# Conditional expert projection, low-rank update, paged windowed attention and token mixing

A Trainium2 kernel in Tile, and a series of changes to it. Each change is traced through the code, then its result is given.

The kernel pushes 64 sequences of 64 tokens through four conditional layers, as 32 tiles of two sequences each. The first phase runs layers 0 and 1, writes rotated keys and values to `kvd` and the turned queries of tiles 0 to 24 to `qTd`, while the generators `windows()`, `copies()` and `rotation(o)` are advanced a step at a time between tiles. The second phase gathers 320 cache rows per sequence from `kvd`, computes masked softmax attention on TensorE, Vector and Scalar, projects the result and mixes tokens with a per-sequence matrix. Matmul outputs pass through seven `ring` banks in PSUM plus one `pyp` bank. `tc.manual_schedule` names all five engines, so each queue keeps code order, and Tile supplies semaphores and slot releases.

## The inputs

The reference program's inputs, by name, type and shape:

~~~text
x: float32 [64, 64, 512]
itok_B_0_15: int32 [64]
itok_B_0_6: int32 [64]
itok_Bx257_0_4111: int32 [64, 257]
itok_B_37_3939: int32 [64]
itok_B_0_7: int32 [64]
fside_8xS_0: float32 [8, 64]
L0_cond_W: float32 [16, 512, 512]
L0_cond_b: float32 [16, 512]
L1_cond_W: float32 [512, 512]
L1_cond_A: float32 [8, 16, 512]
L1_cond_Bm: float32 [8, 512, 16]
L1_cond_scalings: float32 [8]
L2_cond_Wq: float32 [512, 512]
L2_cond_Wk: float32 [256, 512]
L2_cond_Wv: float32 [256, 512]
L2_cond_Wo: float32 [512, 512]
L2_cond_q_norm_scale: float32 [64]
L2_cond_k_norm_scale: float32 [64]
L2_cond_k_blocks: float32 [4112, 4, 16, 64]
L2_cond_v_blocks: float32 [4112, 4, 16, 64]
L3_cond_weights: float32 [8, 64, 64]
~~~

## The kernel

This version passes the check below.

~~~python
from contextlib import ExitStack
import numpy as np
import concourse.bacc as bacc
import concourse.bass as bass
import concourse.tile as tile
from concourse import mybir
from concourse._compat import with_exitstack
from concourse.bass_utils import run_bass_kernel_spmd
from concourse.masks import make_identity
F32 = mybir.dt.float32
I32 = mybir.dt.int32
AF = mybir.ActivationFunctionType
ALU = mybir.AluOpType
AX = mybir.AxisListType
PSUM = bass.MemoryType.PSUM
DRAM = bass.MemoryType.DRAM
B, T, D = 64, 64, 512
NTOK = B * T
KC = D // 128
E = 16
NA, RANK = 8, 16
H, G, HD = 8, 4, 64
BLOCK, NBLK, WINDOW = 16, 257, 256
HALF = HD // 2
EPS = 1e-6
THETA = 10000.0
SCALE = 256.0 ** -0.5
NSUB = 8
NR = (WINDOW - 1 + T + BLOCK - 1 + BLOCK - 1) // BLOCK
NW = (T + BLOCK - 1 + BLOCK - 1) // BLOCK
NPOS = WINDOW + T
NM = 2 * WINDOW + T
NEG = -1.0e30
JOLD = (WINDOW - 1 + BLOCK - 1) // BLOCK + 1
OLD = B * JOLD * BLOCK
GROUPS = [1, 1, 2] + [4] * 7
NG = len(GROUPS)
T0 = [sum(GROUPS[:g]) for g in range(NG)]
LATE = 8
NT = NTOK // 128
PI = float(np.pi)
def bc(ap, shape):
    return ap.to_broadcast(list(shape))
@with_exitstack
def body(ctx: ExitStack, tc: tile.TileContext, a: dict, out: bass.AP):
    nc = tc.nc
    V, S, P, TE = nc.vector, nc.scalar, nc.gpsimd, nc.tensor
    dram = ctx.enter_context(tc.tile_pool(name="dram", bufs=1, space=DRAM))
    kvd = dram.tile([OLD + NTOK, 2 * G * HD], F32, name="kvd")
    x2d = dram.tile([NTOK, D], F32, name="x2d")
    maskd = dram.tile([128, NM], F32, name="maskd")
    qTd = dram.tile([NT * 128, 2 * 2 * 2 * T], F32, name="qTd")
    ctx.enter_context(tc.manual_schedule(
        engines={getattr(mybir.EngineType, e) for e in ("PE", "DVE", "Activation", "Pool", "SP")}
    ))
    const = ctx.enter_context(tc.tile_pool(name="const", bufs=1))
    ident = const.tile([128, 128], F32, name="ident")
    idxn = const.tile([128, 2, B], I32, name="idxn")
    idxh = const.tile([128, NT], I32, name="idxh")
    tok1 = const.tile([1, 4, B], I32, name="tok1")
    cut = const.tile([1, B], I32, name="cut")
    cidx = const.tile([128, JOLD, BLOCK // 4], I32, name="cidx")
    eye2 = const.tile([128, 64], F32, name="eye2")
    late = ctx.enter_context(tc.tile_pool(name="late", bufs=1))
    wq = late.tile([128, KC, D], F32, name="wq")
    gain = late.tile([128, 2, 2, HALF], F32, name="gain")
    gsw = late.tile([128, 2, 2, HALF], F32, name="gsw")
    epst = late.tile([128, 1], F32, name="epst")
    ring = ctx.enter_context(tc.tile_pool(name="ring", bufs=7, space=PSUM))
    pyp = ctx.enter_context(tc.tile_pool(name="pyp", bufs=1, space=PSUM))
    def bank(name):
        return ring.tile([128, 512], F32, tag="ring", name=name)
    x2s, qrs, trig = {}, {}, {}
    def gains(kind, i, pool, X):
        cg = pool.tile([128, HD], F32, name=f"cg{kind}", bufs=2 if kind else LATE)
        sg = pool.tile([128, HD], F32, name=f"sg{kind}", bufs=2 if kind else LATE)
        for t, gn, tr in ((cg, gain, "cos"), (sg, gsw, "sin")):
            X.tensor_tensor(
                t.rearrange("p (h f) -> p h f", h=2), gn[:, kind],
                bc(trig[tr, i // 8][:, i % 8 : i % 8 + 1, :], [128, 2, HALF]), ALU.mult,
            )
        return cg, sg
    def turned(ps, n, to, pool, X, kind, cg, sg):
        psv = ps[:, : n * HD].rearrange("p (h d) -> p h d", d=HD)
        sq = pool.tile([128, n, HD], F32, name=f"sq{kind}", bufs=2)
        S.activation(sq, psv, AF.Square)
        ss = pool.tile([128, n], F32, name=f"ss{kind}", bufs=2)
        V.tensor_reduce(ss, sq, AX.X, ALU.add)
        S.activation(ss, ss, AF.Sqrt, bias=epst, scale=1.0 / HD)
        yield
        rs = pool.tile([128, n], F32, name=f"rs{kind}")
        V.reciprocal(rs, ss)
        qn = pool.tile([128, n, HD], F32, name=f"qn{kind}", bufs=2)
        V.tensor_tensor(qn, psv, bc(rs[:, :, None], [128, n, HD]), ALU.mult)
        yield
        t2 = sq
        for f in range(2):
            fs, of = slice(f * HALF, (f + 1) * HALF), slice((1 - f) * HALF, (2 - f) * HALF)
            V.tensor_tensor(t2[:, :, fs], qn[:, :, of], bc(sg[:, None, fs], [128, n, HALF]), ALU.mult)
        V.tensor_tensor(qn, qn, bc(cg[:, None, :], [128, n, HD]), ALU.mult)
        X.tensor_tensor(to, qn, t2, ALU.add)
    def product(i, w, name, pool=None):
        ps = pool.tile([128, 512], F32, name="py") if pool else bank(name)
        for c in range(KC):
            TE.matmul(ps, x2s[i][:, c, :], w[:, c, :], start=c == 0, stop=c == KC - 1)
        return ps
    def parts_q(i, pq, X, cs=None):
        qr = late.tile([128, H, HD], F32, name="qr", bufs=2)
        qrs[i] = qr.rearrange("p h d -> p (h d)")
        return turned(pq, H, qr, late, X, 0, *(cs or gains(0, i, late, X)))
    def copies(to, pool, ahead):
        waiting = []
        to = to.rearrange("(p j q r) d -> p j q (r d)", p=128, q=BLOCK // 4, r=2)
        for j in range(JOLD):
            for q in range(BLOCK // 4):
                st = pool.tile([128, 2 * 2 * G * HD], F32, name="st", tag="st")
                P.indirect_dma_start(
                    out=st, out_offset=None, in_=a["kvc"].rearrange("(n r) d -> n (r d)", r=2),
                    in_offset=bass.IndirectOffsetOnAxis(ap=cidx[:, j, q : q + 1], axis=0),
                )
                waiting.append((to[:, j, q], st))
                if len(waiting) > ahead:
                    nc.sync.dma_start(*waiting.pop(0))
                yield
        for w in waiting:
            nc.sync.dma_start(*w)
    def run(parts):
        for _ in parts:
            pass
    def turn_q(i, pool=late):
        qrf = qrs.pop(i)
        pqt = bank("pqt")
        for c in range(KC):
            TE.transpose(pqt[:, c * 128 : (c + 1) * 128], qrf[:, c * 128 : (c + 1) * 128], ident)
        qT = pool.tile([128, 2, 2, 2, T], F32, name="qTs", bufs=2 if pool is late else 4)
        for gp in range(2):
            S.copy(
                qT[:, gp].rearrange("p b h t -> p h b t"),
                pqt[:, gp * 256 : (gp + 1) * 256].rearrange("p (h b t) -> p h b t", h=2, b=2),
            )
        nc.sync.dma_start(
            qTd[i * 128 : (i + 1) * 128, :], qT.rearrange("p g b h t -> p (g b h t)")
        )
    with ExitStack() as pa:
        wp = pa.enter_context(tc.tile_pool(name="wp", bufs=4))
        xp = pa.enter_context(tc.tile_pool(name="xp", bufs=5))
        wk = pa.enter_context(tc.tile_pool(name="wk", bufs=1))
        x1p = pa.enter_context(tc.tile_pool(name="x1p", bufs=8))
        wts = pa.enter_context(tc.tile_pool(name="wts", bufs=1))
        ab = pa.enter_context(tc.tile_pool(name="ab", bufs=2))
        su = pa.enter_context(tc.tile_pool(name="su", bufs=1))
        tt = pa.enter_context(tc.tile_pool(name="tt", bufs=1))
        op = pa.enter_context(tc.tile_pool(name="op", bufs=5))
        nc.sync.dma_start(tok1.rearrange("p k b -> p (k b)"), a["toks"])
        idcol = su.tile([B, 1], I32, name="idcol")
        nc.scalar.dma_start(idcol, a["toks"][:, 0:B].rearrange("o b -> b o"))
        toki = su.tile([128, 4, B], I32, name="toki")
        nc.scalar.dma_start(toki.rearrange("p k b -> p (k b)"), a["toks"].partition_broadcast(128))
        invf = su.tile([128, HALF], F32, name="invf")
        nc.scalar.dma_start(invf, a["invf"].partition_broadcast(128))
        nc.scalar.dma_start(
            gain.rearrange("p k h f -> p (k h f)"), a["gains"].partition_broadcast(128)
        )
        make_identity(nc, ident)
        pidx = su.tile([128, 1], I32, name="pidx")
        P.iota(pidx, pattern=[[0, 1]], base=0, channel_multiplier=1)
        brow = su.tile([B, D], F32, name="brow", tag="valp")
        P.indirect_dma_start(
            out=brow, out_offset=None, in_=a["b0"],
            in_offset=bass.IndirectOffsetOnAxis(ap=idcol[:, 0:1], axis=0),
        )
        xs, w0s, x1s, s0s = {}, {}, {}, {}
        def load_x(i):
            xs[i] = xp.tile([128, KC, 128], F32, name="xt")
            nc.sync.dma_start(xs[i].rearrange("p c t -> p (c t)"), a["xT"][i * 128 : (i + 1) * 128, :])
        def load_w0(i, parts=1, queues=(nc.sync, nc.sync)):
            w0s[i] = []
            for b, queue in zip((2 * i, 2 * i + 1), queues):
                w = wp.tile([128, KC, D], F32, name="w")
                r = queue.value_load(tok1[0:1, 0, b : b + 1], min_val=0, max_val=E - 1)
                for n in range(parts):
                    cs = slice(n * KC // parts, (n + 1) * KC // parts)
                    queue.dma_start(
                        w[:, cs], a["W0"][bass.ds(r, 1)].rearrange("a (c p) o -> p (a c) o", p=128)[:, cs]
                    )
                w0s[i].append(w)
        def load_next(i):
            if i + 2 < NT:
                load_x(i + 2)
                load_w0(i + 2)
        def layer0(i, bias=True):
            p0 = bank("p0")
            for c in range(KC):
                for h in range(2):
                    hs = slice(h * T, (h + 1) * T)
                    TE.matmul(p0[hs, :], xs[i][:, c, hs], w0s[i][h][:, c, :], start=c == 0, stop=c == KC - 1)
            w0s.pop(i)
            s0 = s0s[i] = wk.tile([128, D], F32, name="s0")
            S.copy(s0, p0)
            if bias:
                add_bias(i)
        def add_bias(i):
            x1 = x1s[i] = x1p.tile([128, KC, 128], F32, name="x1")
            for c in range(KC):
                P.tensor_tensor(
                    x1[:, c, :].rearrange("p (b t) -> p b t", t=T),
                    xs[i][:, c, :].rearrange("p (b t) -> p b t", t=T),
                    bc(biasT[:, c, 2 * i : 2 * i + 2, None], [128, 2, T]), ALU.add,
                )
            xs.pop(i)
        def turn0(i):
            x1 = x1s[i]
            s0 = s0s.pop(i)
            pt = bank("pt")
            for c in range(KC):
                TE.transpose(pt[:, c * 128 : (c + 1) * 128], s0[:, c * 128 : (c + 1) * 128], ident)
            V.tensor_tensor(x1, pt.rearrange("p (c t) -> p c t", c=KC), x1, ALU.add)
        w1 = wts.tile([128, KC, D], F32, name="w1")
        wkv = wts.tile([128, KC, D], F32, name="wkv")
        def load_weight(t, name):
            nc.sync.dma_start(t, a[name].rearrange("(c p) f -> p c f", p=128))
        aos, bos = {}, {}
        def load_a(o, qs=range(8)):
            if o not in aos:
                aos[o] = ab.tile([128, 4, 2 * RANK, KC], F32, name="ao")
            ao = aos[o]
            for q in qs:
                b = 8 * o + q
                r = nc.sync.value_load(tok1[0:1, 1, b : b + 1], min_val=0, max_val=NA - 1)
                nc.sync.dma_start(
                    ao[:, q // 2, q % 2 * RANK : (q % 2 + 1) * RANK].rearrange("p r c -> p (r c)"),
                    a["aT"][bass.ds(r, 1)].rearrange("a p f -> p (a f)"),
                )
        def load_b(o):
            bo = ab.tile([128, D + 1], F32, name="bo")
            P.indirect_dma_start(
                out=bo, out_offset=None, in_=a["bmT"],
                in_offset=bass.IndirectOffsetOnAxis(ap=idxb[:, o : o + 1], axis=0),
            )
            bos[o] = bo
        def scale_b(o):
            V.tensor_scalar(bos[o][:, :D], bos[o][:, :D], bos[o][:, D:], None, ALU.mult)
        load_x(0)
        load_w0(0, KC, (nc.sync, nc.scalar))
        load_weight(w1, "w1T")
        load_a(0, range(2))
        load_x(1)
        load_w0(1)
        load_a(0, range(2, 4))
        load_weight(wkv, "wkvT")
        kvi = su.tile([128, 1], I32, name="kvi")
        tabi = su.tile([128, NBLK], I32, name="tabi")
        for h in range(2):
            hs = slice(h * B, (h + 1) * B)
            nc.scalar.dma_start(kvi[hs], a["toks"][:, 3 * B :].rearrange("o b -> b o"))
            nc.scalar.dma_start(tabi[hs], a["tab"])
        pidxf = su.tile([128, 1], F32, name="pidxf")
        V.tensor_copy(pidxf, pidx)
        p64 = su.tile([128, 1], I32, name="p64")
        V.tensor_scalar(p64, pidx, 63, None, ALU.bitwise_and)
        p64f = su.tile([128, 1], F32, name="p64f")
        V.tensor_copy(p64f, p64)
        pos = su.tile([128, NT], F32, name="pos")
        for h in range(2):
            hs = slice(h * 64, (h + 1) * 64)
            V.tensor_scalar(pos[hs], toki[hs, 3, h::2], p64f[hs], None, ALU.add)
        p16 = su.tile([128, 1], I32, name="p16")
        V.tensor_scalar(p16, pidx, 4, None, ALU.logical_shift_right)
        p16f = su.tile([128, 1], F32, name="p16f")
        V.tensor_copy(p16f, p16)
        r16 = su.tile([128, 1], I32, name="r16")
        V.tensor_scalar(r16, pidx, 15, None, ALU.bitwise_and)
        r16f = su.tile([128, 1], F32, name="r16f")
        V.tensor_copy(r16f, r16)
        mine = su.tile([128, 8], F32, name="mine")
        P.iota(mine, pattern=[[1, 8]], base=0, channel_multiplier=0, allow_small_or_imprecise_dtypes=True)
        V.tensor_scalar(mine, mine, p16f, None, ALU.is_equal)
        adf = su.tile([128, 8, 8], F32, name="adf")
        V.tensor_copy(adf.rearrange("p o q -> p (o q)"), toki[:, 1, :])
        V.tensor_tensor(adf, adf, bc(mine[:, None, :], [128, 8, 8]), ALU.mult)
        ado = su.tile([128, 8], F32, name="ado")
        V.tensor_reduce(ado, adf, AX.X, ALU.add)
        idxb = su.tile([128, 8], I32, name="idxb")
        V.tensor_scalar(idxb, ado, float(RANK), r16f, ALU.mult, ALU.add)
        load_b(0)
        own2 = su.tile([128, 2], F32, name="own2")
        odd = su.tile([128, 1], I32, name="odd")
        V.tensor_scalar(odd, p16, 1, None, ALU.bitwise_and)
        V.tensor_copy(own2[:, 1:2], odd)
        V.tensor_scalar(own2[:, 0:1], own2[:, 1:2], -1.0, 1.0, ALU.mult, ALU.add)
        def rotation(o):
            sh = [128, 8, HALF]
            lo, hi = 8 * o, 8 * o + 8
            def tmp(name, dt=F32):
                t = tt.tile([128, NBLK], dt, name=name, tag=name)
                return t[:, : 8 * HALF].rearrange("p (n f) -> p n f", f=HALF)
            ang = tmp("ang")
            V.tensor_tensor(
                ang, bc(pos[:, lo:hi, None], sh), bc(invf[:, None, :], sh), ALU.mult
            )
            C1 = 6.28125
            C2 = 2.0 * np.pi - C1
            for name, turn, shift in (("sin", 0.0, 0.0), ("cos", 0.25, 0.5 * PI)):
                r = trig[name, o] = late.tile(sh, F32, name=name, bufs=2)
                ni = tmp("ni", I32)
                V.tensor_scalar(ni, ang, 1.0 / (2.0 * np.pi), turn, ALU.mult, ALU.add)
                nf = tmp("nf")
                V.tensor_copy(nf, ni)
                V.scalar_tensor_tensor(r, nf, -C1, ang, ALU.mult, ALU.add)
                V.scalar_tensor_tensor(r, nf, -float(C2), r, ALU.mult, ALU.add)
                if shift:
                    V.tensor_scalar(r, r, shift, None, ALU.add)
                yield
                for cmp, edge, by in ((ALU.is_gt, PI, -2.0 * PI), (ALU.is_lt, -PI, 2.0 * PI)):
                    V.tensor_scalar(nf, r, edge, by, cmp, ALU.mult)
                    V.tensor_tensor(r, r, nf, ALU.add)
                V.tensor_scalar(r, r, 3.1415925, -3.1415925, ALU.min, ALU.max)
                yield
                S.activation(r, r, AF.Sin)
        def scalars():
            V.tensor_scalar(gain, gain, 1.0, None, ALU.add)
            V.tensor_scalar(gain[:, 0], gain[:, 0], SCALE, None, ALU.mult)
            V.tensor_scalar(gsw[:, :, 0, :], gain[:, :, 1, :], -1.0, None, ALU.mult)
            V.tensor_copy(gsw[:, :, 1, :], gain[:, :, 0, :])
            V.memset(epst, EPS)
            V.tensor_tensor(eye2, ident[:, :64], ident[:, 64:], ALU.add)
            scale_b(0)
        io = su.tile([128, NBLK], F32, name="io")
        P.iota(io, pattern=[[1, NBLK]], base=0, channel_multiplier=0,
               allow_small_or_imprecise_dtypes=True)
        io16 = su.tile([128, BLOCK], F32, name="io16")
        P.iota(io16, pattern=[[1, BLOCK]], base=0, channel_multiplier=0,
               allow_small_or_imprecise_dtypes=True)
        oldr = su.tile([128, 3, B], F32, name="old")
        P.iota(oldr, pattern=[[0, 3], [JOLD * BLOCK // 2, B]], base=0, channel_multiplier=0,
               allow_small_or_imprecise_dtypes=True)
        half4 = su.tile([128, BLOCK // 4], F32, name="half4")
        for h in range(2):
            P.iota(half4[h * B : (h + 1) * B], pattern=[[1, BLOCK // 4]], base=h * BLOCK // 4, channel_multiplier=0,
                   allow_small_or_imprecise_dtypes=True)
        hb = B // 2
        tb = su.tile([128, hb], F32, name="tb")
        P.iota(tb, pattern=[[T, hb]], base=1, channel_multiplier=0, allow_small_or_imprecise_dtypes=True)
        def windows():
            ipos = su.tile([128, 3], F32, name="ipos")
            V.tensor_copy(ipos[:, 0:1], pidxf)
            V.tensor_scalar(ipos[:, 1:2], pidx, 128.0, None, ALU.add)
            V.tensor_scalar(ipos[:, 2:3], p64f, 256.0, None, ALU.add)
            V.tensor_scalar(cut, tok1[:, 3, :], -1.0, WINDOW - 1.0, ALU.mult, ALU.add)
            V.tensor_scalar(cut, cut, 0.0, None, ALU.max)
            s0 = su.tile([128, 1], I32, name="s0")
            V.tensor_scalar(s0, kvi, -(WINDOW - 1.0), 0.0, ALU.add, ALU.max)
            s1 = su.tile([128, 1], I32, name="s1")
            V.tensor_scalar(s1, s0, 4, None, ALU.arith_shift_right)
            sf = su.tile([128, 1], F32, name="sf")
            V.tensor_copy(sf, s1)
            so = su.tile([128, 1], I32, name="so")
            V.tensor_scalar(so, s0, BLOCK - 1, None, ALU.bitwise_and)
            bits = su.tile([128, 4], I32, name="bits")
            bitf = su.tile([128, 4], F32, name="bitf")
            for k in range(4):
                V.tensor_scalar(
                    bits[:, k : k + 1], so, k, 1, ALU.logical_shift_right, ALU.bitwise_and
                )
            V.tensor_copy(bitf, bits)
            w0 = su.tile([128, 1], I32, name="w0")
            V.tensor_scalar(w0, kvi, 4, None, ALU.arith_shift_right)
            wf = su.tile([128, 1], F32, name="wf")
            V.tensor_copy(wf, w0)
            oi = su.tile([128, 1], I32, name="oi")
            V.tensor_scalar(oi, kvi, BLOCK - 1, None, ALU.bitwise_and)
            stat = su.tile([128, NW + 2], F32, name="stat")
            V.tensor_copy(stat[:, NW : NW + 1], oi)
            V.tensor_copy(stat[:, NW + 1 :], so)
            tabf = tt.tile([128, NBLK], F32, name="tabf", tag="tabf")
            V.tensor_copy(tabf, tabi)
            rel = tt.tile([128, NBLK], F32, name="rel", tag="rel")
            wt = su.tile([128, NR], F32, name="wt")
            pick = tt.tile([128, NBLK], F32, name="pick", tag="pick")
            yield
            for start, n, to in ((sf, NR, wt), (wf, NW, stat)):
                V.tensor_scalar(rel, io, start, None, ALU.subtract)
                for j in range(n):
                    V.scalar_tensor_tensor(
                        pick, rel, float(j), tabf, ALU.is_equal, ALU.mult, accum_out=to[:, j : j + 1]
                    )
                    if j % 5 == 4:
                        yield
            V.scalar_tensor_tensor(
                cidx, bc(wt[:, :JOLD, None], [128, JOLD, BLOCK // 4]), BLOCK / 2.0,
                bc(half4[:, None, :], [128, JOLD, BLOCK // 4]), ALU.mult, ALU.add,
            )
            yield
            ns = NW + 2
            diag = su.tile([B, B, ns], F32, name="diag", tag="big")
            V.tensor_tensor(
                diag, bc(ident[:B, :B, None], [B, B, ns]), bc(stat[:B, None, :], [B, B, ns]), ALU.mult
            )
            ones = su.tile([B, 128], F32, name="ones")
            V.memset(ones, 1.0)
            yield
            yield
            ps = bank("pst")
            TE.matmul(ps[:, : B * ns], ones, diag.rearrange("p b n -> p (b n)"), start=True, stop=True)
            psv = ps[:, : B * ns].rearrange("p (b n) -> p b n", n=ns)
            wo_b = su.tile([128, B], F32, name="wo_b")
            V.tensor_copy(wo_b, psv[:, :, NW + 1])
            nf = NW - 2
            wep = su.tile([128, hb, 2], F32, name="wep")
            wem = su.tile([128, hb, nf], F32, name="wem")
            off = su.tile([128, hb], F32, name="off")
            for h in range(2):
                hs, bs = slice(h * 64, (h + 1) * 64), slice(h * hb, (h + 1) * hb)
                V.tensor_copy(wep[hs], psv[hs, bs, 0 : NW : NW - 1])
                V.tensor_copy(wem[hs], psv[hs, bs, 1 : NW - 1])
                V.tensor_copy(off[hs], psv[hs, bs, NW])
            yield
            V.tensor_tensor(tb, tb, off, ALU.subtract)
            basm = su.tile([128, hb, nf], F32, name="basm")
            for n in range(nf):
                V.tensor_scalar(basm[:, :, n], tb, float(BLOCK * (n + 1)), None, ALU.add)
            yield
            sh = [128, BLOCK, hb]
            valp = su.tile([128, BLOCK, hb, 2], F32, name="valp", tag="valp")
            both = su.tile([128, 2, BLOCK, hb], F32, name="both", tag="big")
            cov, tok = both[:, 0], both[:, 1]
            V.tensor_tensor(cov, bc(io16[:, :, None], sh), bc(off[:, None, :], sh), ALU.is_ge)
            V.tensor_tensor(tok, bc(io16[:, :, None], sh), bc(tb[:, None, :], sh), ALU.add)
            V.tensor_tensor(valp[:, :, :, 0], cov, tok, ALU.mult)
            V.tensor_scalar(cov, cov, -1.0, 1.0, ALU.mult, ALU.add)
            V.scalar_tensor_tensor(
                valp[:, :, :, 1], tok, float(BLOCK * (NW - 1)), cov, ALU.add, ALU.mult
            )
            yield
            own = su.tile([128, NR, BLOCK], F32, name="own")
            wepf = wep.rearrange("p b n -> p (b n)")
            wemf = wem.rearrange("p b n -> p (b n)")
            basf = basm.rearrange("p b n -> p (b n)")
            valf = valp.rearrange("p o b n -> p o (b n)")
            hit = su.tile([128, BLOCK, 2 * hb], F32, name="hit", tag="big")
            for j in range(NR):
                V.scalar_tensor_tensor(
                    hit, bc(wepf[:, None, :], [128, BLOCK, 2 * hb]), wt[:, j : j + 1], valf,
                    ALU.is_equal, ALU.mult,
                )
                V.tensor_reduce(own[:, j, :], hit, AX.X, ALU.max)
                yield
            mid = su.tile([128, NR], F32, name="mid")
            jn = NR // 3
            for j0 in range(0, NR, jn):
                sm = [128, jn, nf * hb]
                hm = hit.rearrange("p o e -> p (o e)")[:, : jn * nf * hb].rearrange("p (j e) -> p j e", j=jn)
                V.tensor_tensor(hm, bc(wt[:, j0 : j0 + jn, None], sm), bc(wemf[:, None, :], sm), ALU.is_equal)
                V.tensor_tensor(hm, hm, bc(basf[:, None, :], sm), ALU.mult)
                V.tensor_reduce(mid[:, j0 : j0 + jn], hm, AX.X, ALU.max)
                yield
            so = [128, NR, BLOCK]
            full = hit.rearrange("p o e -> p (o e)")[:, : NR * BLOCK].rearrange("p (j o) -> p j o", o=BLOCK)
            V.tensor_tensor(full, bc(mid[:, :, None], so), bc(io16[:, None, :], so), ALU.add)
            V.scalar_tensor_tensor(full, bc(mid[:, :, None], so), 0.0, full, ALU.is_gt, ALU.mult)
            V.tensor_tensor(own, own, full, ALU.max)
            own = own.rearrange("p j o -> p (j o)")
            yield
            left = NR * BLOCK
            step = hit.rearrange("p o e -> p (o e)")
            for k in (3, 2, 1, 0):
                by = 1 << k
                left -= by
                V.tensor_tensor(step[:, :left], own[:, by : by + left], own[:, :left], ALU.subtract)
                V.scalar_tensor_tensor(
                    own[:, :left], step[:, :left], bitf[:, k : k + 1], own[:, :left], ALU.mult, ALU.add
                )
                yield
            half2 = su.tile([128, 128], F32, name="half2")
            for h in range(2):
                V.tensor_copy(half2[:, h * 64 : (h + 1) * 64], own[:, 256:NPOS])
            row = su.tile([128, 3, B], I32, name="row")
            for c in range(3):
                V.tensor_scalar(
                    row[:, c, :], wo_b, ipos[:, c : c + 1], JOLD * BLOCK - 1.0, ALU.add, ALU.min
                )
            yield
            part = su.tile([128, 3, B], I32, name="part")
            pfl = su.tile([128, 3, B], F32, name="pfl")
            for ops, by in (
                ((3, 1, ALU.logical_shift_right, ALU.bitwise_and), B * JOLD * BLOCK / 2.0),
                ((4, None, ALU.logical_shift_right), BLOCK / 2.0),
                ((BLOCK // 2 - 1, None, ALU.bitwise_and), 1.0),
            ):
                V.tensor_scalar(part, row, *ops)
                V.tensor_copy(pfl, part)
                V.scalar_tensor_tensor(oldr, pfl, by, oldr, ALU.mult, ALU.add)
            yield
            for c in range(3):
                yield
                po = bank("pow")
                TE.transpose(po[:, :128], own[:, c * 128 : (c + 1) * 128] if c < 2 else half2, ident)
                oh = su.tile([128, B], F32, name="oh")
                om = su.tile([128, B], F32, name="om")
                V.tensor_scalar(om, po[:, B : 2 * B], 0.0, float(hb * T), ALU.is_gt, ALU.mult)
                V.tensor_tensor(om, po[:, B : 2 * B], om, ALU.add)
                V.tensor_tensor(om, po[:, :B], om, ALU.max)
                V.scalar_tensor_tensor(oh, om, 0.0, oldr[:, c, :], ALU.is_equal, ALU.mult)
                V.tensor_tensor(oh, oh, om, ALU.add)
                V.tensor_scalar(om, om, 0.0, OLD - 1.0, ALU.is_gt, ALU.mult)
                if c < 2:
                    V.tensor_tensor(idxn[:, c, :], om, oh, ALU.add)
                else:
                    for h in range(2):
                        hs = slice(h * 64, (h + 1) * 64)
                        V.tensor_tensor(idxh[hs], om[hs, h::2], oh[hs, h::2], ALU.add)
        x2ns = {}
        bg, old, turns, asked, made = windows(), copies(kvd[:OLD], op, 3), {}, [], []
        def layer1(tiles):
            o = tiles[0] // 4
            ps = slice(32 * (tiles[0] % 4), 32 * (tiles[-1] % 4) + 32)
            pxa = bank("pxa")
            for c in range(KC):
                for i in tiles:
                    j = i % 4
                    TE.matmul(
                        pxa[32 * j : 32 * j + 32, :128], aos[o][:, j, :, c], x1s[i][:, c, :],
                        start=c == 0, stop=c == KC - 1,
                    )
            xa = wk.tile([128, 2, T], F32, name="xa", bufs=2)
            V.tensor_tensor(
                xa[ps], pxa[ps, :128].rearrange("p (b t) -> p b t", t=T), bc(own2[ps, :, None], [ps.stop - ps.start, 2, T]),
                ALU.mult,
            )
            if tiles[0] % 4 == 0 and o:
                scale_b(o)
            p1 = {}
            for i in tiles:
                p1[i] = bank("p1")
                for c in range(KC):
                    TE.matmul(p1[i], x1s[i][:, c, :], w1[:, c, :], start=c == 0, stop=False)
                x1s.pop(i)
                if i > 3:
                    next(bg, None)
                    next(old, None)
            for i in tiles:
                js = slice(32 * (i % 4), 32 * (i % 4) + 32)
                TE.matmul(
                    p1[i], xa[js].rearrange("p b t -> p (b t)"), bos[o][js, :D], start=False, stop=True
                )
            for i in tiles:
                x2n = x2ns[i] = wk.tile([128, D], F32, name="x2n", bufs=4)
                S.copy(x2n, p1[i])
                nc.sync.dma_start(x2d[i * 128 : (i + 1) * 128, :], x2n)
        def turn_x2(i):
            x2n, pt = x2ns.pop(i), bank("px2")
            for c in range(KC):
                TE.transpose(pt[:, c * 128 : (c + 1) * 128], x2n[:, c * 128 : (c + 1) * 128], ident)
            x2 = x2s[i] = late.tile([128, KC, 128], F32, name="x2", bufs=LATE)
            S.copy(x2.rearrange("p c t -> p (c t)"), pt)
        def keep_kv(i, pk, X):
            kvn = wk.tile([128, 2 * G * HD], F32, name="kvn", bufs=2)
            to = kvn[:, : G * HD].rearrange("p (h d) -> p h d", d=HD)
            run(turned(pk, G, to, wk, X, 1, *gains(1, i, wk, P)))
            S.copy(kvn[:, G * HD :], pk[:, G * HD :])
            nc.sync.dma_start(kvd[OLD + i * 128 : OLD + (i + 1) * 128], kvn)
        scalars()
        biasT = su.tile([128, KC, B], F32, name="biasT")
        layer0(0, False)
        pb = bank("pb")
        for c in range(KC):
            TE.transpose(pb[:, c * B : (c + 1) * B], brow[:, c * 128 : (c + 1) * 128], ident[:B, :B])
        S.copy(biasT.rearrange("p c b -> p (c b)"), pb[:, : KC * B])
        add_bias(0)
        turn0(0)
        load_next(0)
        load_weight(wq, "wqT")
        load_a(0, range(4, 8))
        for c in range(KC):
            cs = slice(c * 128, (c + 1) * 128)
            V.tensor_tensor(w1[:, c, cs], w1[:, c, cs], ident, ALU.add)
        def far():
            um = su.tile([128, NM], F32, name="um")
            for h in range(2):
                P.iota(um[h * 64 : (h + 1) * 64], pattern=[[1, NM]], base=0, channel_multiplier=-1,
                       allow_small_or_imprecise_dtypes=True)
            V.tensor_scalar(um, um, -0.5 * (WINDOW - 1), None, ALU.add)
            V.tensor_tensor(um, um, um, ALU.mult)
            V.tensor_scalar(um, um, 0.25 * WINDOW * WINDOW, NEG, ALU.is_gt, ALU.mult)
            nc.sync.dma_start(maskd, um)
        tiles = [list(range(t, t + n)) for t, n in zip(T0, GROUPS)]
        def other(i):
            next(bg, None)
            next(bg, None)
            o = (i + 2) // 8
            if 0 < o < NT // 8 and i <= 8 * o + 2:
                next(turns.setdefault(o, rotation(o)), None)
            if i > 3:
                for _ in range(2 - i % 2):
                    next(old, None)
        for g in range(NG - 1):
            layer1(tiles[g])
            if g == 0:
                run(rotation(0))
            elif g == 1:
                far()
            n, m = len(tiles[g]), len(tiles[g + 1])
            for k in range(m):
                i0, i = tiles[g + 1][k], tiles[g][k * n // m] if (k + 1) % (m // n) == 0 else None
                layer0(i0)
                load_next(i0)
                other(i0)
                if i0 % 4 == 1 and i0 // 4 + 1 < NT // 4:
                    load_a(i0 // 4 + 1)
                    load_b(i0 // 4 + 1)
                if i is not None:
                    turn_x2(i)
                q = asked.pop() if asked and i is not None else None
                if q is not None:
                    pq = product(q, wq, "pq")
                turn0(i0)
                if q is not None:
                    run(parts_q(q, pq, P))
                    made.append(q)
                if i is not None:
                    keep_kv(i, product(i, wkv, "pk"), P)
                    if i < NT - LATE:
                        asked.append(i)
                    if len(made) > 1:
                        turn_q(made.pop(0))
        layer1(tiles[-1])
        i = NT - LATE
        run(parts_q(i, product(i, wq, "pq"), P))
        made.append(i)
        cs = {i: gains(0, i, late, P) for i in range(NT - LATE + 1, NT)}
        while len(made) > 1:
            turn_q(made.pop(0))
        for i in tiles[-1]:
            turn_x2(i)
        for i in tiles[-1]:
            keep_kv(i, product(i, wkv, "pk"), V if i == NT - 1 else P)
            next(old, None)
            next(bg, None)
        turn_q(made.pop(0))
        for rest in (bg, old, *turns.values()):
            assert next(rest, "done") == "done"
    kvp = ctx.enter_context(tc.tile_pool(name="kvp", bufs=4))
    bp = ctx.enter_context(tc.tile_pool(name="bp", bufs=2))
    kvs, kTs, mbs, prs, pTs, oTs, qTs, pairs, x3s = {}, {}, {}, {}, {}, {}, {}, {}, {}
    def load_kv(i):
        kv = kvs[i] = kvp.tile([128, 5, 2 * G * HD], F32, name="kv")
        for n in range(5):
            at = idxn[:, n % 2, 2 * i + n // 2 :][:, :1] if n < 4 else idxh[:, i : i + 1]
            P.indirect_dma_start(
                out=kv[:, n, :], out_offset=None, in_=kvd,
                in_offset=bass.IndirectOffsetOnAxis(ap=at, axis=0),
            )
    def after_keys(i):
        seen = bp.tile([1, 1], F32, name="seen")
        P.tensor_copy(seen, kTs[i][0:1, 0, 0:1])
    def load_q(i, queue=nc.sync):
        qT = qTs[i] = bp.tile([128, 2, 2, 2, T], F32, name="qT", bufs=4)
        queue.dma_start(
            qT.rearrange("p g b h t -> p (g b h t)"), qTd[i * 128 : (i + 1) * 128, :]
        )
    def load_mask(i):
        mb = mbs[i] = bp.tile([128, 2, NPOS], F32, name="mb", bufs=3)
        for h in range(2):
            r = nc.sync.value_load(cut[0:1, 2 * i + h : 2 * i + h + 1], min_val=0, max_val=WINDOW - 1)
            if h == 0:
                nc.sync.dma_start(mb[:, 0, :], maskd[:, bass.ds(r, NPOS)])
            else:
                nc.sync.dma_start(mb[:, 1, T:], maskd[:, bass.ds(r, WINDOW)])
                nc.sync.dma_start(mb[:, 1, :T], maskd[:, WINDOW:][:, bass.ds(r, T)])
    def load_pair(i):
        x2n = bp.tile([128, D], F32, name="x2r", bufs=3)
        nc.sync.dma_start(x2n, x2d[i * 128 : (i + 1) * 128, :])
        w3 = bp.tile([128, T + 1], F32, name="w3", bufs=5)
        for h in range(2):
            hs, os_ = slice(h * T, (h + 1) * T), slice((1 - h) * T, (2 - h) * T)
            r = nc.sync.value_load(tok1[0:1, 2, 2 * i + h : 2 * i + h + 1], min_val=0, max_val=NSUB - 1)
            w = a["w3b"][bass.ds(r, 1)].rearrange("a c f -> (a c) f")
            if i % 2 == 0 or i == NT - 1:
                nc.sync.dma_start(w3[hs], w)
            else:
                nc.sync.dma_start(w3[hs, :T], w[:, :T])
                nc.sync.dma_start(w3[os_, T:], w[:, T:])
        pairs[i] = (x2n, w3)
    def add_one(i):
        w3 = pairs[i][1]
        P.tensor_tensor(w3[:, :T], w3[:, :T], eye2, ALU.add)
    def keys(i):
        kv = kvs[i]
        kT = kTs[i] = bp.tile([128, 2, 2 * NPOS], F32, name="kT")
        for gp in range(2):
            pk = bank("pkt")
            for n, c in enumerate((0, 1, 4)):
                TE.transpose(pk[:, n * 128 : (n + 1) * 128], kv[:, c, gp * 128 : (gp + 1) * 128], ident)
            S.copy(kT[:, gp, :384], pk[:, :384])
        pk = bank("pkt")
        for gp in range(2):
            for c in range(2):
                n = 2 * gp + c
                TE.transpose(pk[:, n * 128 : (n + 1) * 128], kv[:, 2 + c, gp * 128 : (gp + 1) * 128], ident)
        S.copy(kT[:, :, 384:], pk.rearrange("p (g n) -> p g n", g=2))
    def scores(i):
        kT, mb, qT = kTs.pop(i), mbs.pop(i), qTs.pop(i)
        pr = bp.tile([128, G, 2 * NPOS], F32, name="pr")
        mx = bp.tile([128, G, 2], F32, name="mx")
        sm = bp.tile([128, G, 2], F32, name="sm")
        for gp in range(2):
            for b2 in range(2):
                ps = [bank("ps") for _ in range(2)]
                for g2 in range(2):
                    rows = slice(g2 * 64, (g2 + 1) * 64)
                    TE.matmul(
                        ps[g2][:, :NPOS], qT[rows, gp, b2].rearrange("p h t -> p (h t)"),
                        kT[rows, gp, b2 * NPOS : (b2 + 1) * NPOS], start=True, stop=True,
                    )
                for g2 in range(2):
                    g = 2 * gp + g2
                    p = pr[:, g, b2 * NPOS : (b2 + 1) * NPOS]
                    V.tensor_tensor_reduce(
                        out=p, in0=ps[g2][:, :NPOS], in1=mb[:, b2, :], scale=-1.0, scalar=3.0e38,
                        op0=ALU.add, op1=ALU.min, accum_out=mx[:, g, b2 : b2 + 1],
                    )
                    S.activation(
                        p, p, AF.Exp, bias=mx[:, g, b2 : b2 + 1], scale=-1.0, accum_out=sm[:, g, b2 : b2 + 1],
                    )
        prs[i] = (pr, sm)
    def normalise(i, gp):
        pr, sm = prs[i]
        gs = slice(2 * gp, 2 * gp + 2)
        V.reciprocal(sm[:, gs], sm[:, gs])
        for g in (2 * gp, 2 * gp + 1):
            for b2 in range(2):
                p = pr[:, g, b2 * NPOS : (b2 + 1) * NPOS]
                V.tensor_scalar(p, p, sm[:, g, b2 : b2 + 1], None, ALU.mult)
    def turn(i):
        pr, _ = prs.pop(i)
        pT = pTs[i] = bp.tile([128, G + 1, 512], F32, name="pT")
        for g in range(G):
            pt = bank("ppt")
            for n, at in enumerate((0, 128, 384, 512)):
                TE.transpose(pt[:, n * 128 : (n + 1) * 128], pr[:, g, at : at + 128], ident)
            (S.copy if g % 2 else V.tensor_copy)(pT[:, g, :], pt)
        pt = bank("ppt")
        for g in range(G):
            TE.transpose(pt[:, g * 128 : (g + 1) * 128], pr[:, g, 256:384], ident)
        S.copy(pT[:, G, :], pt)
    def attend(i):
        kv, pT = kvs.pop(i), pTs.pop(i)
        oT = oTs[i] = bp.tile([128, KC, 2, T], F32, name="oT")
        po = [bank("po") for _ in range(2)]
        def product(b2, g, rows, n, c, m, start, stop):
            gp, g2 = divmod(g, 2)
            TE.matmul(
                po[b2][g2 * 64 : (g2 + 1) * 64, gp * 128 : (gp + 1) * 128],
                kv[rows, n, (G + g) * HD : (G + g + 1) * HD], pT[rows, c, m * 128 : (m + 1) * 128],
                start=start, stop=stop,
            )
        for b2 in range(2):
            for gp in range(2):
                for c in range(2):
                    for g in (2 * gp, 2 * gp + 1):
                        n = 2 * b2 + c
                        product(b2, g, slice(0, 128), n, g, n, gp == 0 and c == 0, False)
        for gp in range(2):
            for b2 in range(2):
                for g in (2 * gp, 2 * gp + 1):
                    product(b2, g, slice(b2 * 64, (b2 + 1) * 64), 4, G, g, False, gp == 1)
        for b2 in range(2):
            V.tensor_copy(oT[:, :, b2, :], po[b2][:, :256].rearrange("p (k t) -> p k t", t=T))
    def project(i, ring=False, parts=1):
        py, oT = bank("py") if ring else pyp.tile([128, 512], F32, name="py"), oTs.pop(i)
        x3 = x3s[i] = bp.tile([128, D], F32, name="x3", bufs=4)
        for p in range(parts):
            fs = slice(p * D // parts, (p + 1) * D // parts)
            if p:
                py = bank("py")
            for c in range(KC):
                TE.matmul(
                    py[:, fs], oT[:, c].rearrange("p b t -> p (b t)"), wo[:, c, fs],
                    start=c == 0, stop=c == KC - 1,
                )
            V.tensor_tensor(x3[:, fs], py[:, fs], pairs[i][0][:, fs], ALU.add)
    def last(i):
        pz = [bank("pz") for _ in range(2)]
        for k in range(2):
            for h in range(2):
                hs, to = slice(h * T, (h + 1) * T), (h + k) % 2
                TE.matmul(
                    pz[k][to * T : (to + 1) * T, :], pairs[i + k][1][hs, :T], x3s[i + k][hs], start=True, stop=True
                )
        for k in range(2):
            x3s.pop(i + k)
            w3 = pairs.pop(i + k)[1]
            res = bp.tile([128, D], F32, name="res", bufs=3)
            S.activation(res, pz[k], AF.Identity, bias=w3[:, T:])
            rows = out[(i + k) * 128 : (i + k + 1) * 128, :]
            if k == 0:
                nc.sync.dma_start(rows, res)
            else:
                for h in range(2):
                    nc.sync.dma_start(rows[h * T : (h + 1) * T], res[(1 - h) * T : (2 - h) * T])
    def last_one(i, parts):
        x3, w3 = x3s.pop(i), pairs.pop(i)[1]
        for p in range(parts):
            fs = slice(p * D // parts, (p + 1) * D // parts)
            pz = bank("pz")
            for h in range(2):
                hs = slice(h * T, (h + 1) * T)
                TE.matmul(pz[hs, fs], w3[hs, :T], x3[hs, fs], start=True, stop=True)
            res = bp.tile([128, D], F32, name="res", bufs=3)
            S.activation(res[:, fs], pz[:, fs], AF.Identity, bias=w3[:, T:])
            nc.sync.dma_start(out[i * 128 : (i + 1) * 128, fs], res[:, fs])
    for i in range(2):
        load_kv(i)
    load_q(0)
    load_mask(0)
    parts = {}
    for i in range(NT - LATE + 1, NT - 1):
        pq = product(i, wq, "pq")
        parts[i] = parts_q(i, pq, V, cs[i])
        next(parts[i])
        if i > NT - LATE + 2:
            turn_q(i - 2, bp)
        if i - 1 in parts:
            run(parts.pop(i - 1))
        next(parts[i])
    keys(0)
    load_q(1)
    load_mask(1)
    wo = bp.tile([128, KC, D], F32, name="wo", bufs=1)
    for s in range(NT):
        if s + 2 < NT:
            if s < 2:
                after_keys(s)
            load_kv(s + 2)
            load_mask(s + 2)
        if s and s + 2 < NT:
            load_q(s + 2)
        scores(s)
        if s >= 2:
            add_one(s - 2)
        if s:
            load_pair(s - 1)
            attend(s - 1)
        else:
            parts[NT - 1] = parts_q(NT - 1, product(NT - 1, wq, "pq", pyp), V, cs[NT - 1])
            turn_q(NT - 3, bp)
        if s == 2:
            next(parts[NT - 1])
        normalise(s, 0)
        normalise(s, 1)
        if s % 2 == 0 and s >= 4:
            last(s - 4)
        if s >= 2:
            project(s - 2)
        if s + 1 < NT:
            keys(s + 1)
        if s in (4, 5):
            turn_q(NT - 6 + s, bp)
        elif s in (2, 3):
            run(parts.pop(NT - 4 + s))
        turn(s)
        if s == 0:
            load_q(2)
            nc.sync.dma_start(wo, a["woT"].rearrange("(c p) f -> p c f", p=128))
        elif s == 1:
            next(parts[NT - 1])
    i = NT - 1
    load_pair(i)
    add_one(i - 1)
    add_one(i)
    project(i - 1, ring=True)
    attend(i)
    last(i - 3)
    last_one(i - 1, 1)
    project(i, ring=True, parts=2)
    last_one(i, 2)
def kernel(
    x, itok_B_0_15, itok_B_0_6, itok_Bx257_0_4111, itok_B_37_3939, itok_B_0_7, fside_8xS_0,
    L0_cond_W, L0_cond_b, L1_cond_W, L1_cond_A, L1_cond_Bm, L1_cond_scalings,
    L2_cond_Wq, L2_cond_Wk, L2_cond_Wv, L2_cond_Wo, L2_cond_q_norm_scale, L2_cond_k_norm_scale,
    L2_cond_k_blocks, L2_cond_v_blocks, L3_cond_weights,
):
    n = np.asarray
    def heads(w):
        return n(w).reshape(2, 2, 2, HD, D).transpose(0, 2, 1, 3, 4).reshape(D, D)
    def rows(kv):
        return n(kv).transpose(0, 2, 1, 3).reshape(-1, G * HD)
    arrays = {
        "toks": np.stack([n(itok_B_0_15), n(itok_B_0_6), n(itok_B_0_7), n(itok_B_37_3939)]).reshape(1, -1),
        "tab": n(itok_Bx257_0_4111),
        "xT": n(x).reshape(NT, 128, KC, 128).transpose(0, 3, 2, 1).reshape(NTOK, D),
        "W0": n(L0_cond_W),
        "b0": n(L0_cond_b),
        "w1T": n(L1_cond_W).T,
        "aT": n(L1_cond_A).reshape(NA, RANK, KC, 128).transpose(0, 3, 1, 2).reshape(NA, 128, RANK * KC),
        "bmT": np.concatenate(
            [n(L1_cond_Bm).transpose(0, 2, 1).reshape(NA * RANK, D),
             np.repeat(n(L1_cond_scalings), RANK).reshape(NA * RANK, 1)], axis=1
        ),
        "wqT": heads(L2_cond_Wq).T,
        "wkvT": np.concatenate([n(L2_cond_Wk), n(L2_cond_Wv)]).T,
        "woT": heads(n(L2_cond_Wo).T),
        "gains": np.concatenate([n(L2_cond_q_norm_scale), n(L2_cond_k_norm_scale)]).reshape(1, -1),
        "kvc": np.concatenate([rows(L2_cond_k_blocks), rows(L2_cond_v_blocks)], axis=1),
        "w3b": np.concatenate(
            [n(L3_cond_weights).reshape(NSUB, T, T), n(fside_8xS_0).reshape(NSUB, T, 1)], axis=2
        ),
        "invf": (np.float32(1.0) / np.float32(THETA) ** (np.arange(HALF, dtype=np.float32) / np.float32(HALF)))
        .astype(np.float32).reshape(1, HALF),
    }
    nc = bacc.Bacc("TRN2", target_bir_lowering=False, num_devices=1)
    aps, in_map = {}, {}
    for name, v in arrays.items():
        v = np.ascontiguousarray(v)
        in_map[f"in_{name}"] = v
        aps[name] = nc.dram_tensor(f"in_{name}", v.shape, mybir.dt.from_np(v.dtype), kind="ExternalInput").ap()
    out = nc.dram_tensor("out_0", (NTOK, D), F32, kind="ExternalOutput").ap()
    with tile.TileContext(nc) as tc:
        body(tc, aps, out)
    r = run_bass_kernel_spmd(nc, [in_map], core_ids=[0])
    return n(r.results[0]["out_0"]).reshape(B, T, D)
~~~

## The check

Each version is built for the chip and then run in the instruction-level simulator with its race detector on. The run must end, and the outputs must be finite and agree with the reference within bounds. A version can fail by a data race (a PSUM bank conflict among them), a semaphore race, a deadlock, NaN or inf, wrong values, a read of memory that it has not written, or a refusal by the build. The simulator fills memory that was never written with NaN and refuses most reads of bytes that still belong to an earlier tile. Tile gives a tile its slot at its first write; tiles of one tag take their slots in the order in which the code first writes them, while other ready work may be reordered; a deadlock over slots is found when the kernel is built.

## Change 1, to the kernel above

~~~diff
--- before.py
+++ after.py
@@ -573,7 +573,8 @@
         load_a(0, range(4, 8))
         for c in range(KC):
             cs = slice(c * 128, (c + 1) * 128)
-            V.tensor_tensor(w1[:, c, cs], w1[:, c, cs], ident, ALU.add)
+            (P if c % 2 else V).tensor_tensor(w1[:, c, cs], w1[:, c, cs], ident, ALU.add)
+        scale_b(0)
         def far():
             um = su.tile([128, NM], F32, name="um")
             for h in range(2):
@@ -585,10 +586,11 @@
             nc.sync.dma_start(maskd, um)
         tiles = [list(range(t, t + n)) for t, n in zip(T0, GROUPS)]
         def other(i):
-            next(bg, None)
-            next(bg, None)
+            if i > 1:
+                next(bg, None)
+                next(bg, None)
             o = (i + 2) // 8
-            if 0 < o < NT // 8 and i <= 8 * o + 2:
+            if 0 < o < NT // 8 and i <= 8 * o + 1:
                 next(turns.setdefault(o, rotation(o)), None)
             if i > 3:
                 for _ in range(2 - i % 2):
~~~

The change splits the additions of `ident` into `w1` between Pool and Vector, adds a `scale_b(0)` call after them, holds back `bg` at tile 1, and shortens the tile range in which `other` advances `rotation(o)`. Two things are to be checked: whether `rotation(o)` issues its last `AF.Sin` before `gains` reads `trig`, and whether `bos[0]` is multiplied by its scale column exactly once.

`rotation(o)` yields four times, and the `S.activation(r, r, AF.Sin)` on `cos` stands after the fourth yield, so it needs a fifth `next`. For o = 1, `i <= 8 * o + 1` leaves tiles 6, 7, 8 and 9: four calls. That Sin is issued only by the closing `assert next(rest, "done") == "done"`, after `gains` has read raw values for tiles 8 to 15.

The `cos` tag has `bufs=2`. `rotation(2)` takes the slot of `rotation(0)`, so `rotation(3)` needs that of `rotation(1)`, which is released only after the late Sin. Scalar, strict FIFO by the Trainium skill's PSUM page, reaches that Sin behind Sqrt activations. Their `ss` comes from `V.tensor_reduce` calls queued on Vector behind the first write of the fourth `cos` tile, that of `rotation(3)`, `V.scalar_tensor_tensor(r, nf, -C1, ang, ALU.mult, ALU.add)`. That write waits for the slot, and the circle closes.

`bos[0]` is multiplied in `scalars()` and again by the new call. Also, tile 4's first gather in `copies` follows six `bg` steps, while the seventh writes `cidx`. Both need a run; the slot deadlock stops the build.

Verdict: it deadlocks.

Result: the version deadlocked.

~~~text
DeadlockException: Deadlock detected!
Tile cos_4141 (needed by I-4146, InstTensorScalarPtr from kernel.py::309) is waiting for a slot of tag 'cos' (without tag= or offset=, a tile's tag is its name) of pool 'late' (bufs=2); all of that tag's slots are held by cos_1458, cos_2806.
If the tiles on a line above must be live at the same time, raise bufs= for their tag or give some of them another tag.
  line 920, in kernel: with tile.TileContext(nc) as tc:
~~~

## Change 2, to the kernel above

~~~diff
--- before.py
+++ after.py
@@ -641,7 +641,7 @@
             assert next(rest, "done") == "done"
     kvp = ctx.enter_context(tc.tile_pool(name="kvp", bufs=4))
     bp = ctx.enter_context(tc.tile_pool(name="bp", bufs=2))
-    kvs, kTs, mbs, prs, pTs, oTs, qTs, pairs, x3s = {}, {}, {}, {}, {}, {}, {}, {}, {}
+    kvs, kTs, mbs, prs, mxs, pTs, oTs, qTs, pairs, x3s = {}, {}, {}, {}, {}, {}, {}, {}, {}, {}
     def load_kv(i):
         kv = kvs[i] = kvp.tile([128, 5, 2 * G * HD], F32, name="kv")
         for n in range(5):
@@ -650,9 +650,9 @@
                 out=kv[:, n, :], out_offset=None, in_=kvd,
                 in_offset=bass.IndirectOffsetOnAxis(ap=at, axis=0),
             )
-    def after_keys(i):
+    def after_scores(i):
         seen = bp.tile([1, 1], F32, name="seen")
-        P.tensor_copy(seen, kTs[i][0:1, 0, 0:1])
+        P.tensor_copy(seen, mxs[i][0][0:1, 1, 1:2])
     def load_q(i, queue=nc.sync):
         qT = qTs[i] = bp.tile([128, 2, 2, 2, T], F32, name="qT", bufs=4)
         queue.dma_start(
@@ -701,7 +701,7 @@
     def scores(i):
         kT, mb, qT = kTs.pop(i), mbs.pop(i), qTs.pop(i)
         pr = bp.tile([128, G, 2 * NPOS], F32, name="pr")
-        mx = bp.tile([128, G, 2], F32, name="mx")
+        mxs[i] = [bp.tile([128, 2, 2], F32, name=f"mx{gp}") for gp in range(2)]
         sm = bp.tile([128, G, 2], F32, name="sm")
         for gp in range(2):
             for b2 in range(2):
@@ -717,10 +717,10 @@
                     p = pr[:, g, b2 * NPOS : (b2 + 1) * NPOS]
                     V.tensor_tensor_reduce(
                         out=p, in0=ps[g2][:, :NPOS], in1=mb[:, b2, :], scale=-1.0, scalar=3.0e38,
-                        op0=ALU.add, op1=ALU.min, accum_out=mx[:, g, b2 : b2 + 1],
+                        op0=ALU.add, op1=ALU.min, accum_out=mxs[i][gp][:, g2, b2 : b2 + 1],
                     )
                     S.activation(
-                        p, p, AF.Exp, bias=mx[:, g, b2 : b2 + 1], scale=-1.0, accum_out=sm[:, g, b2 : b2 + 1],
+                        p, p, AF.Exp, bias=mxs[i][gp][:, g2, b2 : b2 + 1], scale=-1.0, accum_out=sm[:, g, b2 : b2 + 1],
                     )
         prs[i] = (pr, sm)
     def normalise(i, gp):
@@ -815,6 +815,8 @@
     load_mask(0)
     parts = {}
     for i in range(NT - LATE + 1, NT - 1):
+        if i == NT - 2:
+            keys(0)
         pq = product(i, wq, "pq")
         parts[i] = parts_q(i, pq, V, cs[i])
         next(parts[i])
@@ -823,19 +825,18 @@
         if i - 1 in parts:
             run(parts.pop(i - 1))
         next(parts[i])
-    keys(0)
     load_q(1)
     load_mask(1)
     wo = bp.tile([128, KC, D], F32, name="wo", bufs=1)
     for s in range(NT):
         if s + 2 < NT:
-            if s < 2:
-                after_keys(s)
-            load_kv(s + 2)
             load_mask(s + 2)
         if s and s + 2 < NT:
             load_q(s + 2)
         scores(s)
+        if s + 2 < NT:
+            after_scores(s)
+            load_kv(s + 2)
         if s >= 2:
             add_one(s - 2)
         if s:
~~~

The change splits `mx` into two tiles per step, makes Pool read the first before `load_kv(s + 2)`, now placed after `scores(s)`, and moves `keys(0)` into the loop over late query tiles. Two things are to be checked: whether Pool's wait on `mxs[s][0]` never depends on work queued behind it, and whether `keys(0)` gets its `ring` banks without a circular wait.

Pool's copy reads `mxs[i][0][0:1, 1, 1:2]`, the column written by Vector's fourth `tensor_tensor_reduce` of `scores(s)`. That write needs `kT` from `keys(s)` and the `mb` and `qT` loads, all issued earlier; `kv` for step s was gathered two steps before, or ahead of the loop. Behind the copy stand `load_kv(s + 2)` and `add_one(s - 2)`. Their readers, `keys(s + 2)`, `attend(s + 2)` and `last`, come in step s + 1 or later. The gather takes one of four `kv` slots, that of s - 2, last read by `attend(s - 2)` in step s - 1. `mx0` has two slots, and its rewrite in step s + 2 waits for the copy of step s, which is ahead. Every wait of Pool points backward.

`keys(0)` runs at i = 30 and takes three of seven `ring` banks. Each earlier `pq` bank had its last reader, the `qn` multiplication, issued by the second `next(parts[i])` of its own iteration. `pqt` and `pkt` banks are read by `S.copy` inside the function that fills them. `kvs[0]` was gathered before the loop, so no circle forms.

Verdict: it passes the check.

Result: the version passed the check.

## Change 3, to the kernel above

~~~diff
--- before.py
+++ after.py
@@ -276,8 +276,9 @@
         P.iota(mine, pattern=[[1, 8]], base=0, channel_multiplier=0, allow_small_or_imprecise_dtypes=True)
         V.tensor_scalar(mine, mine, p16f, None, ALU.is_equal)
         adf = su.tile([128, 8, 8], F32, name="adf")
-        V.tensor_copy(adf.rearrange("p o q -> p (o q)"), toki[:, 1, :])
-        V.tensor_tensor(adf, adf, bc(mine[:, None, :], [128, 8, 8]), ALU.mult)
+        V.tensor_tensor(
+            adf, toki[:, 1, :].rearrange("p (o q) -> p o q", q=8), bc(mine[:, None, :], [128, 8, 8]), ALU.mult
+        )
         ado = su.tile([128, 8], F32, name="ado")
         V.tensor_reduce(ado, adf, AX.X, ALU.add)
         idxb = su.tile([128, 8], I32, name="idxb")
~~~

The change drops the copy of `toki[:, 1, :]` into `adf` and lets one `V.tensor_tensor` multiply the int32 `toki` slice directly by the float32 `mine`, writing `adf`. Two things are to be checked: whether the instruction accepts inputs of two dtypes and converts the integers to their float values, and whether the `(o q)` view of `toki` pairs each element with the same `mine` column as before.

`toki[:, 1, :]` is I32 and `mine` is F32; the output `adf` is F32. The Trainium skill's page on VectorE states that the engine computes in fp32 and converts integer operands, exactly below 2^24. The numbers here index a table of `NA` = 8 entries, since `value_load` bounds them by `NA - 1`, so the conversion loses nothing. The kernel already feeds an I32 stream to fp32 arithmetic in `V.tensor_scalar(pos[hs], toki[hs, 3, h::2], p64f[hs], None, ALU.add)`. Both inputs are in SBUF and start at partition 0, hence in one quadrant.

The view `"p (o q) -> p o q"` with q = 8 puts element 8 * o + q at place (o, q). The removed copy wrote `adf` through `"p o q -> p (o q)"`, which is the same flat index. `mine[:, None, :]` repeats over o and is 1 only where q equals p >> 4, so each sum in `ado` selects one number per o.

All 64 elements of `adf` are written by the product before `V.tensor_reduce` reads them, and the product waits for the DMA that fills `toki`. `idxb` receives the same row indices.

Verdict: it passes the check.

Result: the version passed the check.

## Change 4, to the kernel above

~~~diff
--- before.py
+++ after.py
@@ -164,6 +164,22 @@
         make_identity(nc, ident)
         pidx = su.tile([128, 1], I32, name="pidx")
         P.iota(pidx, pattern=[[0, 1]], base=0, channel_multiplier=1)
+        one = su.tile([1, 128], F32, name="one")
+        V.memset(one, 1.0)
+        tokf = su.tile([1, 4, B], F32, name="tokf")
+        V.tensor_copy(tokf, tok1)
+        ptok = bank("ptok")
+        TE.matmul(ptok[:B, 4 * B : 4 * B + 1], tokf[:, 0, :], one[:, :1], start=True, stop=True)
+        for h in range(2):
+            TE.matmul(
+                ptok[h * B : (h + 1) * B, 4 * B + 1 : 4 * B + 2], tokf[:, 3, :], one[:, :1], start=True, stop=True
+            )
+        TE.matmul(ptok[:, : 4 * B], one, tokf.rearrange("p k b -> p (k b)"), start=True, stop=True)
+        toki = ptok[:, : 4 * B].rearrange("p (k b) -> p k b", k=4)
+        idcol = su.tile([B, 1], I32, name="idcol")
+        V.tensor_copy(idcol, ptok[:B, 4 * B : 4 * B + 1])
+        kvi = su.tile([128, 1], I32, name="kvi")
+        V.tensor_copy(kvi, ptok[:, 4 * B + 1 : 4 * B + 2])
         brow = su.tile([B, D], F32, name="brow", tag="valp")
         P.indirect_dma_start(
             out=brow, out_offset=None, in_=a["b0"],
@@ -174,16 +190,19 @@
             xs[i] = xp.tile([128, KC, 128], F32, name="xt")
             nc.sync.dma_start(xs[i].rearrange("p c t -> p (c t)"), a["xT"][i * 128 : (i + 1) * 128, :])
         def load_w0(i, parts=1, queues=(nc.sync, nc.sync)):
-            w0s[i] = []
-            for b, queue in zip((2 * i, 2 * i + 1), queues):
-                w = wp.tile([128, KC, D], F32, name="w")
-                r = queue.value_load(tok1[0:1, 0, b : b + 1], min_val=0, max_val=E - 1)
-                for n in range(parts):
-                    cs = slice(n * KC // parts, (n + 1) * KC // parts)
-                    queue.dma_start(
-                        w[:, cs], a["W0"][bass.ds(r, 1)].rearrange("a (c p) o -> p (a c) o", p=128)[:, cs]
+            w0s[i] = [wp.tile([128, KC, D], F32, name="w") for _ in range(2)]
+            def row(h):
+                b = 2 * i + h
+                return queues[h].value_load(tok1[0:1, 0, b : b + 1], min_val=0, max_val=E - 1)
+            first = [row(h) for h in range(2)] if parts > 1 else []
+            for n in range(parts):
+                cs = slice(n * KC // parts, (n + 1) * KC // parts)
+                for h in range(2):
+                    r = first[h] if first else row(h)
+                    queues[h].dma_start(
+                        w0s[i][h][:, cs],
+                        a["W0"][bass.ds(r, 1)].rearrange("a (c p) o -> p (a c) o", p=128)[:, cs],
                     )
-                w0s[i].append(w)
         def load_next(i):
             if i + 2 < NT:
                 load_x(i + 2)
~~~

The change derives `toki`, `idcol` and `kvi` from `tok1` through matmuls into `ptok`, beside the existing loads, and interleaves the chunk loads in `load_w0`. Two things are to be checked: whether `ptok` keeps every column intact until its last Vector read, and whether the repeated `idcol` and `kvi` tiles hand over their single `su` slots with every reader seeing the right values.

Four matmuls write `ptok`, each with `start=True, stop=True`: column 256 on 64 partitions, column 257 on two halves, then columns 0 to 255 on all 128. The Trainium skill's PSUM page states that a starting matmul clears written-bits over the bank and the quadrants it writes, not data. Columns 256 and 257 thus keep their values under the last matmul, and no accumulating matmul follows. With K = 1 each output is a token number times 1.0 in F32. The last reads of `ptok` are Vector's, for `pos` and `adf`, both ahead of `layer0(0, False)`; its `ring` slot is released only after them.

The first `idcol` is written by the Scalar-queue DMA and has no reader. The second takes the slot after that DMA, is written by `V.tensor_copy`, and feeds the `brow` gather. For `kvi` the first tile is Vector's and has no reader. The later tile is loaded by DMA, and `windows()` looks the name up when it runs, so it reads that one.

In `load_w0`, first writes of `w` still go h = 0, then h = 1, and `first` keeps each queue's own row for its four chunks.

Verdict: it passes the check.

Result: the version passed the check.

## Change 5, to the kernel above

~~~diff
--- before.py
+++ after.py
@@ -322,9 +322,9 @@
             V.tensor_scalar(gain[:, 0], gain[:, 0], SCALE, None, ALU.mult)
             V.tensor_scalar(gsw[:, :, 0, :], gain[:, :, 1, :], -1.0, None, ALU.mult)
             V.tensor_copy(gsw[:, :, 1, :], gain[:, :, 0, :])
-            V.memset(epst, EPS)
-            V.tensor_tensor(eye2, ident[:, :64], ident[:, 64:], ALU.add)
-            scale_b(0)
+        V.memset(epst, EPS)
+        V.tensor_tensor(eye2, ident[:, :64], ident[:, 64:], ALU.add)
+        scale_b(0)
         io = su.tile([128, NBLK], F32, name="io")
         P.iota(io, pattern=[[1, NBLK]], base=0, channel_multiplier=0,
                allow_small_or_imprecise_dtypes=True)
@@ -511,6 +511,7 @@
                         V.tensor_tensor(idxh[hs], om[hs, h::2], oh[hs, h::2], ALU.add)
         x2ns = {}
         bg, old, turns, asked, made = windows(), copies(kvd[:OLD], op, 3), {}, [], []
+        held = []
         def layer1(tiles):
             o = tiles[0] // 4
             ps = slice(32 * (tiles[0] % 4), 32 * (tiles[-1] % 4) + 32)
~~~

The change moves the `epst` memset, the `eye2` addition and `scale_b(0)` out of `scalars()` to the point where that function is defined, and adds an unused list `held`. Two things are to be checked: whether `scale_b(0)` runs exactly once, after the gather of `load_b(0)`, and whether Vector's earlier waits for `ident` and `bos[0]` depend on no Vector work queued behind them.

`scale_b(0)` now stands directly after the body of `scalars()`, at the outer level, so it executes once. The call inside `scalars()` is gone, and `layer1` calls `scale_b(o)` only under `tiles[0] % 4 == 0 and o`, which excludes o = 0. `load_b(0)` stands earlier: it sets `bos[0]` and issues the gather that fills all 513 columns. The in-place multiplication reads what the gather writes, so Tile makes Vector wait for it. The first matmul that reads `bos[0]` is in `layer1(tiles[0])`, later in the code.

Vector's wait rests on the gather, which needs `idxb` and Pool's earlier work. `idxb` is written by Vector ahead of the new lines from `ado` and `r16f`; `mine` comes from a Pool iota and `toki` from a Scalar-queue DMA. The gather's tile is the first of the `bo` tag, which has two slots. `ident` is filled by `make_identity`, issued before any of this. The `gain` and `gsw` operations, now behind the wait, feed none of these. The Pool iotas that follow, such as `io` and `tb`, wait for no Vector result either.

`epst` and `eye2` are written well before `turned` and `add_one` read them, and `held` issues nothing.

Verdict: it passes the check.

Result: the version passed the check.
